# A change to a kernel

A Trainium2 kernel in Tile. Each change is traced through the code before it is run; then its result is given, and at the end why.

## The inputs

The reference program's inputs, by name, type and shape:

~~~text
x: float32 [4, 512, 512]
ctx_2048: float32 [4, 64, 512]
itok_Sx4_0_63: int32 [512, 4]
g_xattn: float32 [2]
g_ffn: float32 [2]
L0_xattn_desc_router: float32 [64, 512]
L0_xattn_W_q: float32 [512, 512]
L0_xattn_b_q: float32 [512]
L0_ffn_gate_w: float32 [32, 512]
L0_ffn_bias: float32 [32]
L0_ffn_w_gate: float32 [32, 256, 512]
L0_ffn_w_up: float32 [32, 256, 512]
L0_ffn_w_down: float32 [32, 512, 256]
L0_ffn_sg: float32 [256, 512]
L0_ffn_su: float32 [256, 512]
L0_ffn_sd: float32 [512, 256]
L1_ffn_router_w: float32 [8, 512]
L1_ffn_gate_w: float32 [8, 512, 352]
L1_ffn_up_w: float32 [8, 512, 352]
L1_ffn_down_w: float32 [8, 352, 512]
L1_ffn_s_gate_w: float32 [512, 704]
L1_ffn_s_gate_b: float32 [704]
L1_ffn_s_up_w: float32 [512, 704]
L1_ffn_s_up_b: float32 [704]
L1_ffn_s_down_w: float32 [704, 512]
L1_ffn_s_down_b: float32 [512]
~~~

## The kernel

This version passes the check below. Parts that the changes do not touch are left out, as marked.

~~~python
import math
from contextlib import ExitStack
import concourse.bass as bass
import concourse.tile as tile
from concourse import mybir
from concourse._compat import with_exitstack
from concourse.masks import make_identity
F32 = mybir.dt.float32
I32 = mybir.dt.int32
AF = mybir.ActivationFunctionType
ALU = mybir.AluOpType
AX = mybir.AxisListType
PSUM = bass.MemoryType.PSUM
DRAM = bass.MemoryType.DRAM
P = 128
B, S, D = 4, 512, 512
T = B * S
NT = T // P
TB = S // P
DC = D // P
N = 64
KSET = 4
HEADS = 16
HD = D // HEADS
E0, K0, I0, CAP = 32, 6, 256, 192
SCALE0 = 1.5
LIMIT0 = 10.0
HC = CAP - P
NT2 = 3 * E0 // 2
NSLOT = E0 * CAP
E1, I1 = 8, 352
# ... lines 32 to 37 stand in the diff
NW = 3
WROW = 2 * DC * I1
IS = [2 * P + P // 2, 3 * P]
GROUPS = [[TB * b + g for b in range(B)] for g in range(TB)]
EARLY = 2
PLACE = {t: (g, j) for g, ts in enumerate(GROUPS) for j, t in enumerate(ts)}
# ... lines 44 to 52 left out
def flamingo_gated(
    ctx: ExitStack,
    tc: tile.TileContext,
    x, xT, ctxs, kblk, vblk, itok, g_xattn, g_ffn,
    descT, w_q, b_q,
    gate0T, bias0, wgu0, wd0, wsgu0, wsd0,
    gate1T, wgu1, wd1, wsgu1a, wsgu1b, wsd1, sgb1, sub1, sdb1,
    out,
):
    nc = tc.nc
    V, A, G, PE = nc.vector, nc.scalar, nc.gpsimd, nc.tensor
    const = ctx.enter_context(tc.tile_pool(name="const", bufs=1))
    dram = ctx.enter_context(tc.tile_pool(name="dram", bufs=1, space=DRAM))
    sm = ctx.enter_context(tc.tile_pool(name="sm", bufs=2))
    work = ctx.enter_context(tc.tile_pool(name="work", bufs=2))
    ps_t = ctx.enter_context(tc.tile_pool(name="ps_t", bufs=2, space=PSUM))
    ps = ctx.enter_context(tc.tile_pool(name="ps", bufs=2, space=PSUM))
    h_dram = dram.tile([T, D + E0], F32, name="h_dram")
    y_dram = dram.tile([NSLOT + P, D], F32, name="y_dram")
    cnt_dram = dram.tile([(NT + 1) * E0, P], F32, name="cnt_dram")
    h4_dram = dram.tile([T, D], F32, name="h4_dram")
    slot_dram = dram.tile([E1 * T, 2], F32, name="slot_dram")
    y4_dram = dram.tile([2 * T, D], F32, name="y4_dram")
    xs = [const.tile([P, D], F32, name=f"x{t}") for t in range(NT)]
# ... lines 77 to 84 left out
    itok_sb = const.tile([P, TB, KSET], I32, name="itok_sb")
# ... lines 86 to 108 left out
    A.activation(gx, gx, AF.Tanh)
    A.activation(gf, gf, AF.Tanh)
    ident = const.tile([P, P], F32, name="ident")
    make_identity(nc, ident)
    ones = const.tile([P, P], F32, name="ones")
    V.memset(ones, 1.0)
    tri = const.tile([P, P], F32, name="tri")
    G.affine_select(
        out=tri, in_=ones, compare_op=ALU.is_gt, fill=0.0, base=0,
# ... lines 118 to 121 left out
    tokid = const.tile([P, NT], I32, name="tokid")
    G.iota(tokid, pattern=[[P, NT]], base=0, channel_multiplier=1)
# ... lines 124 to 132 left out
    G.iota(iota_i, pattern=[[1, N]], base=0, channel_multiplier=0)
# ... lines 134 to 147 left out
    G.iota(expert_i, pattern=[[2, NQ], [0, 3]], base=0, channel_multiplier=0)
# ... lines 149 to 154 left out
    G.iota(zrow_i, pattern=[[-3 * P, NQ], [-2 * P, 2]], base=NSLOT, channel_multiplier=1)
# ... lines 156 to 178 left out
    def exp_parts(e, c, m, q):
        magic = 12582912.0
# ... lines 181 to 208 left out
    before = ExitStack()
    ENG = mybir.EngineType
    before.enter_context(tc.manual_schedule(engines={ENG.PE, ENG.DVE, ENG.Activation}))
# ... lines 212 to 248 left out
    A.activation(mrow, pm, AF.Identity, accum_out=msum)
# ... lines 250 to 267 left out
    PARTS = [[0], [1], [2, 3]]
# ... lines 269 to 291 left out
    def pick1(u):
        na = len(PARTS[u])
        n = B * na
        a = sm12.tile([P, 5, n], F32, name=f"a1_{u}", tag="a1", bufs=2)
# ... lines 296 to 301 left out
        p, a0 = divmod(PARTS[u][0], 2)
# ... lines 303 to 322 left out
    def mix1(u):
# ... lines 324 to 333 left out
        def sums(kk, a):
# ... lines 335 to 362 left out
    def norm2(p):
        nm, ss, va, nb, _ = [norms2[p][:, j, :] for j in range(5)]
# ... lines 365 to 376 left out
    def logits2(p):
# ... lines 378 to 385 left out
        A.copy(lT[: 2 * E0, :], pl[: 2 * E0, :])
# ... lines 387 to 389 left out
        lgs[p] = sm12.tile([P, NP * E0], F32, name=f"lg{p}", tag="lg", bufs=2)
        A.copy(lgs[p], plt.rearrange("p k e -> p (k e)"))
# ... lines 392 to 395 left out
    sel2 = sm12.tile([P, B, TB, E0], F32, name="sel2")
    rows2 = sm12.tile([P, B, TB, E0], F32, name="rows2")
    G.memset(rows2[:, :, 0, :], 0.0)
    def gate2(p):
        lg, (w, u, z, c, m, q, _) = lgs[p], [chain[:, j, :] for j in range(7)]
        V.scalar_tensor_tensor(c, lg, -1.0, lg, ALU.mult, ALU.min)
        exp_parts(u, c, m, q)
        yield
# ... lines 404 to 411 left out
        V.scalar_tensor_tensor(w, lg, 0.0, w, ALU.max, ALU.add)
        yield
# ... lines 414 to 419 left out
        yield
# ... lines 421 to 424 left out
        V.tensor_scalar(
            sel, mr.rearrange("p (k a) e -> p k a e", a=2)[:, :, :, :E0], HIT, None, ALU.is_equal
# ... lines 427 to 432 left out
        yield
# ... lines 434 to 443 left out
        hd = h_dram.rearrange("(k j p) d -> p k j d", j=TB, p=P)
        for a in range(2):
            nc.sync.dma_start(out=hd[:, :, 2 * p + a, D:], in_=wts[:, :, a, :])
    def load_w0(w, wgu_d, wd_d):
        wgu = wbuf[w % NW][:, : 2 * DC * I0].rearrange("p (c i) -> p c i", c=DC)
        wd = wbuf[w % NW][:, 2 * DC * I0 :][:, : I0 // P * D].rearrange("p (c d) -> p c d", d=D)
        nc.sync.dma_start(out=wgu, in_=wgu_d)
        nc.sync.dma_start(out=wd, in_=wd_d)
        return wgu, wd
# ... lines 453 to 457 left out
    def shared0(g, wgu, wd, early):
        it = work.tile([P, I0 // P, S], F32, name=f"it0s_{g}", tag="it")
        for ic in range(I0 // P):
            pg = ps.tile([P, S], F32, name=f"pg0s_{g}_{ic}", tag="g")
            pu = ps.tile([P, S], F32, name=f"pu0s_{g}_{ic}", tag="u")
            for i0, p_ in ((0, pg), (I0, pu)):
                for c in range(DC):
                    PE.matmul(
# ... lines 466 to 471 stand in the diff
                A.mul(it[:, ic, :], pu, gf[:, 0:1])
                G.tensor_tensor(it[:, ic, :], it[:, ic, :], sg, ALU.mult)
                G.tensor_scalar(it[:, ic, :], it[:, ic, :], lim[:, 0:1], lim[:, 1:2], ALU.min, ALU.max)
            else:
                V.scalar_tensor_tensor(it[:, ic, :], sg, gf[:, 0:1], pu, ALU.mult, ALU.mult)
                V.tensor_scalar(it[:, ic, :], it[:, ic, :], lim[:, 0:1], lim[:, 1:2], ALU.min, ALU.max)
            yield
        for j, t in enumerate(GROUPS[g]):
            po = ps.tile([P, D], F32, name=f"po0s_{t}", tag="o")
            if early:
                PE.matmul(po, lhsT=ident, rhs=xs[t], start=True, stop=False)
            for ic in range(I0 // P):
                PE.matmul(
                    po, lhsT=it[:, ic, j * P : (j + 1) * P], rhs=wd[:, ic, :],
                    start=(ic == 0 and not early), stop=(ic == I0 // P - 1),
                )
            if early:
                A.copy(xs[t], po)
            else:
                V.tensor_tensor(xs[t], po, xs[t], ALU.add)
            yield
    def run(steps):
        for _ in steps:
            pass
    ws0 = load_w0(0, wsgu0, wsd0)
# ... lines 497 to 499 left out
    run(pick1(0))
    look1(1)
    next(mix[0])
    next(mix[0])
    score1(1)
    run(pick1(1))
    look1(2)
    next(mix[1])
    next(mix[1])
    pick = pick1(2)
    next(pick)
    norm2(0)
    turn2(0)
    run(pick)
    logits2(0)
    for _ in range(2):
        next(mix[2])
        next(mix[2])
    route0, route1 = gate2(0), gate2(1)
    early0, early1 = [shared0(g, *ws0, True) for g in range(EARLY)]
    next(early0)
    next(route0)
    norm2(1)
    next(early0)
    turn2(1)
    run(route0)
    logits2(1)
    run(early0)
    next(early1)
    next(early1)
    for _ in range(4):
        next(route1)
# ... lines 532 to 537 left out
    V.tensor_tensor(rows2, rows2, upto[:, :B, None, :].to_broadcast([P, B, TB, E0]), ALU.add)
    ptot = ps.tile([P, NT, E0], F32, name="ptot", tag="g")
    prior = rows2.rearrange("p k j e -> p (k j) e")
    PE.matmul(ptot[:, : NT - 1, :], lhsT=ones, rhs=prior[:, 1:, :], start=True, stop=True)
    PE.matmul(ptot[:, NT - 1, :], lhsT=ones, rhs=upto[:, B, :], start=True, stop=True)
    run(route1)
    pcnt = ps.tile([P, B, P], F32, name="pcnt", tag="u")
    for k in range(B):
        PE.matmul(pcnt[:, k, :], lhsT=sel2[:, k, :, :], rhs=tri1, start=True, stop=False)
        PE.matmul(pcnt[:, k, :], lhsT=rows2[:, k, :, :], rhs=ones, start=False, stop=True)
    counts = work.tile([P, B, P], F32, name="counts", tag="row", bufs=NROW)
    A.copy(counts, pcnt)
    nc.sync.dma_start(out=cnt_dram[: NT * E0, :].rearrange("(k p) t -> p k t", p=P), in_=counts)
    ppos = ps.tile([P, NT, E0], F32, name="ppos", tag="o")
    PE.matmul(ppos, lhsT=tri, rhs=sel2.rearrange("p k j e -> p (k j) e"), start=True, stop=False)
    PE.matmul(ppos, lhsT=ones, rhs=prior, start=False, stop=True)
    ended = flat[:, : NT * E0]
# ... lines 555 to 559 left out
    for r, h, s_, p_ in ((0, 0, 0, slice(0, P)), (2, 0, 1, slice(0, P)), (1, 1, 0, slice(0, HC)), (1, 1, 1, slice(HC, P))):
        V.scalar_tensor_tensor(
            lookf[p_, :, r], in_tile[p_, h, s_::2], float(E0), expert[p_, :, r], ALU.mult, ALU.add
        )
    look2 = const.tile([P, NT2], I32, name="look2")
    V.tensor_copy(look2, lookf.rearrange("p q r -> p (q r)"))
    tok2 = const.tile([P, NT2], F32, name="tok2")
    V.scalar_tensor_tensor(
        tok2, lookf.rearrange("p q r -> p (q r)"), float(P // E0), neg4e.rearrange("p q r -> p (q r)"),
# ... lines 569 to 571 left out
    get2 = const.tile([P, NT2], I32, name="get2")
    rows_of = const.tile([P, NT, 8], I32, name="rows_of")
# ... lines 574 to 576 left out
    back_, zrow_ = [
        v.rearrange("p q s -> p (q s)")[:, None, :].to_broadcast([P, NT, E0]) for v in (back, zrow)
    ]
    V.scalar_tensor_tensor(key2, ppos, float(P), back_, ALU.is_ge, ALU.mult)
    V.tensor_tensor(key2, key2, ppos, ALU.subtract)
    V.scalar_tensor_tensor(
        kept2, ppos, float(CAP), sel2.rearrange("p k j e -> p (k j) e"), ALU.is_lt, ALU.mult
# ... lines 584 to 586 left out
    run(early1)
    before.close()
    by_hand = ExitStack()
    by_hand.enter_context(tc.manual_schedule(engines={ENG.PE, ENG.DVE}))
    loop = ExitStack()
    loop.enter_context(tc.manual_schedule(engines={ENG.Pool, ENG.SP}))
    def views4(w):
        wgu = wbuf[w % NW][:, :WROW].rearrange("p (a c i) -> p a c i", a=2, c=DC)
        return wgu, wbuf[w % NW][:, WROW:].rearrange("p (c d) -> p c d", d=D)
    chunks = [(0, P), (P, P), (2 * P, I1 - 2 * P)]
# ... lines 597 to 609 stand in the diff
    def parts0(i):
        q, r = divmod(i, 3)
        if r == 1:
            return [(slice(0, HC), 2 * q), (slice(HC, P), 2 * q + 1)]
        return [(slice(0, P), 2 * q + r // 2)]
    def weights0(i):
        for _, e in parts0(i):
# ... lines 617 to 620 left out
    def find0(k):
        found[k] = work.tile([P, 4, P], F32, name=f"found{k}", tag="xn")
        for j, i in enumerate(FIND[k]):
            G.indirect_dma_start(
                out=found[k][:, j, :],
                out_offset=None,
                in_=cnt_dram[:, :],
                in_offset=bass.IndirectOffsetOnAxis(ap=look2[:, i : i + 1], axis=0),
                bounds_check=(NT + 1) * E0 - 1,
                oob_is_err=False,
            )
            yield
    def count0(k):
# ... lines 634 to 639 left out
        V.tensor_scalar(get2[:, c], tok, float(T - 1), None, ALU.min)
    def get0(i):
        rows0[i] = work.tile([P, D + E0], F32, name=f"xb{i}", tag="row", bufs=NROW)
        G.indirect_dma_start(
            out=rows0[i],
            out_offset=None,
            in_=h_dram[:, :],
            in_offset=bass.IndirectOffsetOnAxis(ap=get2[:, i : i + 1], axis=0),
            bounds_check=T - 1,
            oob_is_err=False,
# ... lines 650 to 653 left out
    def up0(i):
        xbT, xb = xbTs.pop(i), rows0.pop(i)
        gu = ps.tile([P, 2 * I0], F32, name=f"gu{i}", tag="g")
# ... lines 657 to 663 left out
        A.activation(sg[:, :I0], gu[:, :I0], AF.Silu)
# ... lines 665 to 669 left out
    def turn0(i):
        pt = ps.tile([P, I0 // P, P], F32, name=f"ptj{i}", tag="u")
# ... lines 672 to 675 left out
        A.copy(its[i], pt)
    def down0(i):
        it = its.pop(i)
        po = ps.tile([P, D], F32, name=f"pob{i}", tag="o")
# ... lines 680 to 688 left out
    def mean3(b):
        pmn = ps.tile([P, D], F32, name=f"pmn{b}", tag="o")
        h = slice(b % 2 * N, (b % 2 + 1) * N)
        PE.matmul(pmn, lhsT=inv_n[h, :], rhs=ctx_sb[h, b // 2, :], start=True, stop=True)
        for t in range(b * TB, (b + 1) * TB):
            n = N if t % TB == TB - 1 else P
# ... lines 695 to 697 left out
    for k in range(2):
        run(find0(k))
# ... lines 700 to 705 left out
    run(find0(2))
    k2 = sm12.tile([P, NT, 8], F32, name="k2")
    for t in range(NT):
        V.max(out=k2[:, t, :], in_=key2[:, t, :])
    V.tensor_scalar(rows_of, k2, -1.0, zrow[:, 0, 0:1], ALU.mult, ALU.add)
    some = [t for t in range(NT) if FETCH[t] < K0]
# ... lines 712 to 714 left out
    beyond = const.tile([P, 1], I32, name="beyond")
# ... lines 716 to 719 left out
    for i in range(NT2):
# ... lines 721 to 730 left out
        next(find, None)
# ... lines 732 to 734 left out
        elif i + 3 == NT2:
            ws0 = load_w0(1 + E0, wsgu0, wsd0)
        nc.sync.dma_start(out=y_dram[i * P : (i + 1) * P, :], in_=y)
        if i < B:
            mean3(i)
        if i == B:
            pov = ps.tile([P, len(some)], F32, name="pov", tag="o")
            PE.matmul(pov, lhsT=ones, rhs=over, start=True, stop=True)
            n_over = sm12.tile([P, 1], F32, name="n_over")
            V.tensor_reduce(n_over, pov, AX.X, ALU.add)
# ... lines 745 to 751 stand in the diff
    scope3 = ExitStack()
    between = scope3.enter_context(tc.tile_pool(name="between", bufs=1))
    TURN = [2, 0, 3, 1]
    FIRST = [2, 3, 0, 1]
    T2 = 2 * TB
    s4, mr4 = [[c4.tile([P, T2, E1 + 6], F32, name=f"{n}_{i}") for i in range(2)] for n in ("s4", "mr4")]
    v84, rep4 = [[c4.tile([P, T2, 8], F32, name=f"{n}_{i}") for i in range(2)] for n in ("v84", "rep4")]
    sel4 = [c4.tile([P, T2, E1], F32, name=f"sel4_{i}") for i in range(2)]
# ... lines 760 to 762 left out
    prior4 = c4.tile([P, NT + 1, E1], F32, name="prior4")
    G.memset(prior4[:, 0, :], 0.0)
    base_i = c4.tile([P, E1], I32, name="base_i")
    G.iota(base_i, pattern=[[-T, E1]], base=E1 * T, channel_multiplier=0)
    base4 = c4.tile([P, E1], F32, name="base4")
    G.tensor_copy(base4, base_i)
    ent = c4.tile([P, NT, 2, 2], F32, name="ent")
    ent_i = c4.tile([P, NT, 2], I32, name="ent_i")
    for i in range(2):
        for k in range(2):
            g, g2 = TURN[2 * i : 2 * i + 2]
            G.iota(
                ent_i[:, i * T2 : (i + 1) * T2, k].rearrange("p (g j) -> p g j", g=2),
                pattern=[[(g2 - g) * P, 2], [TB * P, TB]], base=1 + k * T + g * P, channel_multiplier=1,
            )
    G.tensor_copy(ent[:, :, :, 0], ent_i)
    cmask = c4.tile([P, N], F32, name="cmask")
    for h in range(2):
        G.affine_select(
            out=cmask[h * N : (h + 1) * N, :], in_=ones[h * N : (h + 1) * N, :N], compare_op=ALU.is_ge,
            fill=0.0, base=0, pattern=[[-1, N]], channel_multiplier=1,
        )
    gate1p = c4.tile([P, DC, 32], F32, name="gate1p")
    G.memset(gate1p, 0.0)
    G.tensor_copy(gate1p[:, :, :E1], gate1_sb)
    fold = c4.tile([P, E1], F32, name="fold")
# ... lines 789 to 791 left out
    tile_i = c4.tile([P, NT4], I32, name="tile_i")
    G.iota(
        tile_i[:, :NTS].rearrange("p (k w) -> p k w", w=NW), pattern=[[1, NTS // NW], [NTS // NW, NW]],
        base=0, channel_multiplier=0,
    )
    G.iota(tile_i[:, NTS:], pattern=[[1, NT4 - NTS]], base=NTS, channel_multiplier=0)
    stats4 = [c4.tile([P, 3, TB], F32, name=f"st4_{g}") for g in range(B)]
    def look4(t):
# ... lines 800 to 802 left out
        A.activation(
            sq, xs[t], AF.Square, bias=stats4[g][:, 1, j : j + 1], accum_out=stats4[g][:, 2, j : j + 1]
        )
    def fetch(t, k):
        yk = between.tile([P, D], F32, name=f"yk{t}_{k}", tag="yk", bufs=NYK)
        G.indirect_dma_start(
            out=yk,
            out_offset=None,
            in_=y_dram[:, :],
            in_offset=bass.IndirectOffsetOnAxis(ap=rows_of[:, t, k : k + 1], axis=0),
            bounds_check=NSLOT + P - 1,
            oob_is_err=False,
        )
        return yk
    def sums4():
        todo = [(t, k) for g in FIRST for t in GROUPS[g] for k in range(FETCH[t])]
        coming = [fetch(*todo[n]) for n in range(NYK)]
        for n, (t, k) in enumerate(todo):
            g, j = PLACE[t]
            if k < FETCH[t] - 1:
                V.tensor_tensor(xs[t], xs[t], coming.pop(0), ALU.add)
            else:
                V.scalar_tensor_tensor(
                    xs[t], xs[t], 1.0, coming.pop(0), ALU.mult, ALU.add, accum_out=stats4[g][:, 0, j : j + 1]
                )
                look4(t)
            if n + NYK < len(todo):
                coming.append(fetch(*todo[n + NYK]))
            yield
    def scales4(g, tag):
        a = sm4.tile([P, 2, TB], F32, name=f"va4_{tag}", tag="va4", bufs=3)
        V.tensor_scalar(a[:, 0, :], stats4[g][:, 2, :], 1.0 / D, EPS, ALU.mult, ALU.add)
        rs = rsqrt(a[:, 0, :], TB, f"ln4_{tag}")
        V.tensor_tensor(a[:, 1, :], stats4[g][:, 1, :], rs, ALU.mult)
        return rs, a[:, 1, :]
    rows4n = {}
# ... lines 839 to 850 stand in the diff
            PE.matmul(pl[32 * c : 32 * c + 32, :], lhsT=gate1p[:, c, :], rhs=lnT[g][:, c, :], start=True, stop=True)
        lT = work.tile([P, S], F32, name=f"lT4_{g}", tag="xn")
        A.copy(lT, pl)
        yield
        pl = ps_t.tile([P, TB, E1], F32, name=f"plt4_{g}", tag="pt")
        for j in range(TB):
            PE.matmul(pl[:, j, :], lhsT=lT[:, j * P : (j + 1) * P], rhs=fold, start=True, stop=True)
        def take():
            i, h = divmod(TURN.index(g), 2)
            h = slice(h * TB, (h + 1) * TB)
            s, v8, rep, mr, sel = [v[i][:, h] for v in (s4, v84, rep4, mr4, sel4)]
            V.tensor_copy(s[:, :, :E1], pl)
            for j in range(TB):
                V.max(out=v8[:, j, :], in_=s[:, j, :E1])
            V.tensor_copy(rep[:, :, :2], v8[:, :, :2])
            for j in range(TB):
                V.match_replace(out=mr[:, j, :], in_to_replace=rep[:, j, :], in_values=s[:, j, :], imm_value=HIT)
            V.tensor_scalar(sel, mr[:, :, :E1], HIT, None, ALU.is_equal)
            n = TURN.index(g) * TB
            for j in range(TB):
                V.tensor_tensor(prior4[:, n + j + 1, :], prior4[:, n + j, :], sel[:, j, :], ALU.add)
        yield take
    def places4(i):
        pos = ps.tile([P, T2, E1], F32, name=f"pos4_{i}", tag="u")
# ... lines 875 to 881 stand in the diff
            key, pos, -1.0, base4[:, None, :].to_broadcast([P, T2, E1]), ALU.mult, ALU.add
        )
        V.tensor_tensor(key, key, sel, ALU.mult)
        k8 = sm4.tile([P, T2, 8], F32, name=f"k84_{i}", tag="k84", bufs=1)
        for j in range(T2):
# ... lines 887 to 921 stand in the diff
    nc.sync.dma_start(out=ub_sb, in_=sub1)
# ... lines 923 to 933 stand in the diff
        for t in some:
            for k in range(FETCH[t], K0):
                V.tensor_tensor(xs[t], xs[t], fetch(t, k), ALU.add)
    by_hand.enter_context(tc.manual_schedule(engines={ENG.PE, ENG.DVE}))
    cneg = c4.tile([P, N], F32, name="cneg")
    V.tensor_scalar(cneg, cmask, 1.0, 10000.0, ALU.subtract, ALU.mult)
    inv_sqrt_hd = 1.0 / math.sqrt(HD)
    queries = []
    def query3():
        rs, nb = scales4(B - 1, "q")
        for j, t in enumerate(GROUPS[B - 1]):
            q = work.tile([P, D], F32, name=f"q{t}", tag="row", bufs=NROW)
            A.activation(q, xs[t], AF.Identity, bias=nb[:, j : j + 1], scale=rs[:, j : j + 1])
            queries.append(q)
    def stage3(pair):
        bs = pairs3[pair]
        last = GROUPS[B - 1][2 * pair : 2 * pair + 2]
        qs = queries[2 * pair : 2 * pair + 2]
        qT2 = work.tile([P, 2, DC, N], F32, name=f"qT{pair}", tag="xnT", bufs=3)
        qTs = [qT2[:, j] for j in range(2)]
        for qT, q, t in zip(qTs, qs, last):
            transposed(qT, q, f"ptq{t}", part=slice(P - N, P))
        yield
        at_, aT_ = [lnT[1 + 2 * pair][:, c : c + 2, :] for c in (0, 2)]
# ... lines 958 to 964 stand in the diff
                for cc in range(2):
                    c = 2 * half + cc
                    PE.matmul(
                        pq[j * N : (j + 1) * N, 4 * cc : 4 * cc + 4, :],
                        lhsT=qTs[j][:, c, :], rhs=kbs[j][:, c, :, :], start=True, stop=True,
                    )
            pqs.append(pq)
        yield
# ... lines 973 to 978 left out
        mx = sm.tile([P, HEADS], F32, name=f"mx{pair}", tag="mx")
        V.tensor_reduce(mx, at, AX.X, ALU.max)
        V.tensor_tensor(at, at, mx[:, :, None].to_broadcast([P, HEADS, N]), ALU.subtract)
        A.activation(at, at, AF.Exp)
        yield
# ... lines 984 to 986 left out
        yield
        for half in range(2):
            pt = ps_t.tile([P, 4, P], F32, name=f"pta{pair}_{half}", tag="pt")
# ... lines 990 to 992 left out
            A.copy(aT[:, 4 * half : 4 * half + 4, :], pt)
        pas = []
        for j, b in enumerate(bs):
            pa = ps.tile([P, D], F32, name=f"pa{b}", tag="o")
            for r in range(HEADS // 2):
                PE.matmul(
                    pa[N:P, r * 2 * HD : (r + 1) * 2 * HD],
                    lhsT=aT[:, r, j * N : (j + 1) * N], rhs=vbs[j][:, r, :, :], start=True, stop=True,
                )
            pas.append(pa)
        yield
        for t, pa in zip(last, pas):
# ... lines 1005 to 1010 left out
        yield
    def shared4(u, w, g, wd2=None):
        wgu, wd = views_s4(u, w)
        it = work.tile([P, 3, S], F32, name=f"it1_{u}_{g}", tag="it")
        for ic in range(3):
            pg = ps.tile([P, S], F32, name=f"pg1_{u}_{g}_{ic}", tag="g")
            pu = ps.tile([P, S], F32, name=f"pu1_{u}_{g}_{ic}", tag="u")
            parts = [(slice(0, P), slice(0, S))]
            if u == 0 and ic == 2:
                parts = [(slice(h * N, (h + 1) * N), slice(h * S // 2, (h + 1) * S // 2)) for h in range(2)]
            n = S // len(parts)
            i = slice(ic * P, min(ic * P + P, IS[u]))
            for a, p_ in enumerate((pg, pu)):
                for c in range(DC):
                    for m, k in parts:
                        PE.matmul(
                            p_[m, :n], lhsT=wgu[:, a, c, i], rhs=lnT[g][:, c, k], start=(c == 0), stop=(c == DC - 1)
                        )
            yield
            sg = work.tile([P, S], F32, name=f"sg1_{u}_{g}_{ic}", tag="sg")
            A.activation(sg[:, :n], pg[:, :n], AF.Silu, bias=gb_sb[:, u, ic : ic + 1])
            V.scalar_tensor_tensor(
                it[:, ic, :n], pu[:, :n], ub_sb[:, u, ic : ic + 1], sg[:, :n], ALU.add, ALU.mult
            )
            yield
        for j in range(TB // 2):
            two = (j, j + TB // 2)
            pos = [ps.tile([P, D], F32, name=f"po1_{u}_{g}_{k}", tag="o") for k in two]
            for po, k in zip(pos, two):
                last = 2 if u == 0 else 3
                for ic in range(last):
                    PE.matmul(
                        po, lhsT=it[:, ic, k * P : (k + 1) * P], rhs=wd[:, ic, :] if ic < 2 else wd2,
                        start=(ic == 0), stop=(ic == 2),
                    )
            if u == 0:
                for h, po in enumerate(pos):
                    h = slice(h * N, (h + 1) * N)
                    PE.matmul(po, lhsT=it[h, 2, j * P : (j + 1) * P], rhs=wd[h, 2, :], start=False, stop=True)
            for po, k in zip(pos, two):
                t = GROUPS[g][k]
                V.scalar_tensor_tensor(xs[t], po, gf[:, 1:2], xs[t], ALU.mult, ALU.add)
# ... lines 1053 to 1193 stand in the diff
            out_offset=None,
            in_=src[:, :],
            in_offset=bass.IndirectOffsetOnAxis(ap=idx, axis=0),
            bounds_check=n - 1,
# ... lines 1198 to 1227 stand in the diff
    nc.sync.dma_start(out=wd2, in_=wsd1[IS[0] + 2 * P :, :])
    half_db = d4.tile([P, D], F32, name="half_db")
    nc.sync.dma_start(out=half_db, in_=sdb1.partition_broadcast(P))
    V.tensor_scalar(half_db, half_db, gf[:, 1:2], 0.5, ALU.mult, ALU.mult)
    xrs, xrTs, xqs, sgs, its = {}, {}, {}, {}, {}
    B4 = P // 32
    def rows4(i):
        xrs[i] = work.tile([P, D], F32, name=f"xr{i}", tag="row", bufs=NROW)
        gather(xrs[i], h4_dram, gat4[:, i : i + 1], T)
    def in4(i):
        xrTs[i] = work.tile([P, DC, P], F32, name=f"xrT{i}", tag="xnT", bufs=3)
        x32 = work.tile([P, DC, B4, 32], F32, name=f"x32_{i}", tag="row", bufs=NROW)
        A.copy(x32, xrs.pop(i).rearrange("p (r c d) -> p c r d", r=B4, c=DC))
        transposed(xrTs[i], x32.rearrange("p c r d -> p (c r d)"), f"ptr{i}")
    def pair_rows4(i):
        rp = d4.tile([P, 2, D], F32, name=f"rp{i}", tag="rp", bufs=3)
        for j in range(2):
            gather(rp[:, j, :], h4_dram, gat4[:, i + j : i + j + 1], T)
# ... lines 1246 to 1259 left out
    def up4(i):
        (wgu, _), xbT = views4(at4[i]), xrTs.pop(i)
        pg = ps.tile([P, I1], F32, name=f"pgr{i}", tag="g")
        pu = ps.tile([P, I1], F32, name=f"pur{i}", tag="u")
        for a, p_ in enumerate((pg, pu)):
            for c in range(DC):
                PE.matmul(p_, lhsT=xbT[:, c, :], rhs=wgu[:, a, c, :], start=(c == 0), stop=(c == DC - 1))
        sg = work.tile([P, 512], F32, name=f"sgr{i}", tag="sg")
        A.activation(sg[:, :I1], pg, AF.Silu)
        V.scalar_tensor_tensor(sg[:, :I1], pu, slots[:, 1, i : i + 1], sg[:, :I1], ALU.mult, ALU.mult)
        sgs[i] = sg
    def turn4(i, tag="it"):
# ... lines 1272 to 1276 left out
        A.copy(it[:, 0:2, :], pt[:, 0:2, :])
        A.copy(it[: I1 - 2 * P, 2, :], pt[: I1 - 2 * P, 2, :])
        its[i] = it
    def down4(i):
        (_, wd), it = views4(at4[i]), its.pop(i)
        po = ps.tile([P, D], F32, name=f"por{i}", tag="o")
        for ic, (i0, ni) in enumerate(chunks):
            PE.matmul(po, lhsT=it[:ni, ic, :], rhs=wd[:ni, ic, :], start=(ic == 0), stop=(ic == 2))
        yr = work.tile([P, D], F32, name=f"yr{i}", tag="row", bufs=NROW)
        V.tensor_tensor(yr, po, half_db, ALU.add)
        d = G.indirect_dma_start(
            out=y4_dram[:, :],
            out_offset=bass.IndirectOffsetOnAxis(ap=put4[:, i : i + 1], axis=0),
            in_=yr,
            in_offset=None,
            bounds_check=2 * T - 1,
            oob_is_err=False,
        )
        tc.declare_no_dep(d.ins, group="y4", reason="rows are distinct")
        tc.add_to_no_dep_group("y4", d.ins)
    after = [shared4(1, W5, g, wd2) for g in range(B)]
# ... lines 1298 to 1300 left out
    in_order = ExitStack()
    in_order.enter_context(tc.manual_schedule(engines={ENG.Activation, ENG.Pool}))
    in4(0)
    up4(0)
    weights4(NW - 1)
# ... lines 1306 to 1308 left out
    turn4(0)
    for i in range(NTS):
        if i + 1 < NTS:
            up4(i + 1)
        if i + 2 < NTS:
            (in4 if i + 2 < BYPE else in4_blocks)(i + 2)
# ... lines 1315 to 1321 stand in the diff
        elif i + NW == NTS:
            load_shared4(1, W5)
        if i + 1 < NTS:
# ... lines 1325 to 1331 stand in the diff
            weights4(i)
            rows4(i)
            in4(i)
            up4(i)
            turn4(i, "xn")
            down4(i)
    for t in [t for ts in GROUPS for t in ts]:
        for k in range(2):
            yr = work.tile([P, D], F32, name=f"y4_{t}_{k}", tag="row", bufs=NROW)
            nc.sync.dma_start(out=yr, in_=y4_dram[k * T + t * P : k * T + (t + 1) * P, :])
            V.tensor_tensor(xs[t], xs[t], yr, ALU.add)
    for steps in after:
        run(steps)
def _host_layout(i):
# ... lines 1346 to 1358 left out
    def beside(g, u):
        return np.concatenate([t(g), t(u)], axis=-1)
    def by_chunk(v):
        v = np.asarray(v)
        v = np.concatenate([v[: IS[0]], v[IS[0] - P // 2 :]])
        return np.ascontiguousarray(v.reshape(2, 3, P).transpose(2, 0, 1))
    def shared1(part):
        return np.stack([k_major(np.asarray(i[f"L1_ffn_s_{n}_w"])[:, part]) for n in ("gate", "up")], axis=1)
    c = np.ascontiguousarray
    ctxs = np.asarray(i["ctx_2048"])
    kblk = np.zeros((B, 4, HD, DC, 4, N), ctxs.dtype)
    vblk = np.zeros((B, 2, N, HEADS // 2, 2, HD), ctxs.dtype)
    for j in range(4):
        kblk[:, j, :, :, j] = ctxs.reshape(B, N, DC, 4, HD)[:, :, :, j].transpose(0, 3, 2, 1)
    for j in range(2):
        vblk[:, j, :, :, j] = ctxs.reshape(B, N, HEADS // 2, 2, HD)[:, :, :, j]
    kblk = kblk.reshape(B, P, DC, 4, N)
    vblk = vblk.reshape(B, P, HEADS // 2, 2, HD)
    return {
        "x": c(np.asarray(i["x"]).reshape(T, D)),
        "xT": c(np.asarray(i["x"]).reshape(B, TB, P, DC, P).transpose(1, 4, 3, 0, 2).reshape(B, P, DC, S)),
        "ctx": c(ctxs),
        "kblk": c(kblk),
        "vblk": c(vblk),
# ... lines 1383 to 1387 left out
        "b_q": c(np.asarray(i["L0_xattn_b_q"]).reshape(DC, P).T),
# ... lines 1389 to 1395 left out
        "wgu1": c(
            np.stack([by_32(i["L1_ffn_gate_w"]), by_32(i["L1_ffn_up_w"])], axis=2).reshape(E1 * P, WROW)
# ... lines 1398 to 1401 left out
        "wsgu1a": shared1(slice(0, IS[0])),
        "wsgu1b": shared1(slice(IS[0], IS[0] + IS[1])),
        "wsd1": c(np.asarray(i["L1_ffn_s_down_w"])),
# ... lines 1405 to 1423 left out
~~~

## The check

Each version is built for the chip and then run in the instruction-level simulator with its race detector on. The run must end, and the outputs must be finite and agree with the reference within bounds. A version can fail by a data race, a semaphore race, a deadlock, NaN or inf, wrong values, a read of memory that it has not written, or a refusal by the build. The simulator fills memory that was never written with NaN and refuses most reads of bytes that still belong to an earlier tile. Tile gives a tile its slot at its first write; tiles of one tag take their slots in the order in which the code first writes them, while other ready work may be reordered; a deadlock over slots is found when the kernel is built. The race detector takes semaphore waits and drains, with what follows from them, as order. Queue order serves between TensorE's matmuls and transposes, except in the row-tile case below; on another engine it does not order a compute instruction's write after an earlier compute instruction's read, whatever the distance. It also counts as data races, when nothing orders them, two engines on one PSUM bank and 32-partition quadrant, reads included; two matmuls from different row tiles of one tiling mode into one bank and quadrant; and two Pool instructions in which different Q7 cores both read or both write the same 16 partitions, the cores being counted from each operand's start partition. A wait on an engine's compute instruction covers its earlier compute instructions. Most reads of SBUF or PSUM bytes last written under another tensor's name are refused, padding included.

## Change 1, to the kernel above

~~~diff
--- before.py
+++ after.py
@@ -32,6 +32,14 @@
 NT4 = (2 * T + E1 * (P - 1)) // P
 NTS = 2 * T // P + E1 // 2
 NCOL4 = E1 * T // P
+ORDER = """
+k*2 e2*2 s*5 e2*2 e2 s e2 s e2 s e2 s s*7
+e3*2 s*2 e3*2 n2*5 e3 s*2 e3 s*2 e3 s*2 e3 s*2
+t2*4 l2 d2 s*5 l2 s*4 d2*2 l2 q s*2 d2*2
+a0 a1 s*2 d2 a0 s*3 a0 d2*2 s*4 d2*2 a0*2 k a1 s*6 a0 s*4 n0*5 t0*4 l0 d0
+a1 l0 s*3 d0 l0 a1 d0 s*4 a1 r0 a1 d0*2 n3*5 r0*4 s*4 d0 s*3 d0 s d0 s d0 s d0 s s*2
+r0*4 t3*4 n1*5 l3 t1*4 l3 l1 l3 l1 d3 l1 r1 d3*2 r1*8 d3*2 p*2 d3*3 p*2 d3*2 p w*2 d1*7 p d1 p*2 d1*2
+"""
 FETCH = [K0] * 9 + [5, 4, 3, 3, 3, 2, 2]
 NROW = 9
 NYK = 7
@@ -466,6 +474,8 @@
                         p_, lhsT=wgu[:, c, i0 + ic * P : i0 + (ic + 1) * P], rhs=lnT[g][:, c, :],
                         start=(c == 0), stop=(c == DC - 1),
                     )
+            if not early:
+                yield
             sg = work.tile([P, 512], F32, name=f"sg0s_{g}_{ic}", tag="sg")
             A.activation(sg, pg, AF.Silu)
             if early:
@@ -597,13 +607,13 @@
     def views_s4(u, w):
         gu, d = wbuf[w % NW][:, : 2 * DC * IS[u]], wbuf[w % NW][:, 2 * DC * IS[u] :]
         return gu.rearrange("p (a c i) -> p a c i", a=2, c=DC), d[:, : (3 - u) * D].rearrange("p (c d) -> p c d", d=D)
-    def load_shared4(u, w):
+    def load_shared4(u, w, q=nc.sync):
         wgu, wd = views_s4(u, w)
-        nc.sync.dma_start(out=wgu, in_=(wsgu1a, wsgu1b)[u])
-        nc.sync.dma_start(out=wd[:, 0:2, :], in_=wsd1[u * IS[0] :, :][: 2 * P, :].rearrange("(c p) d -> p c d", p=P))
+        q.dma_start(out=wgu, in_=(wsgu1a, wsgu1b)[u])
+        q.dma_start(out=wd[:, 0:2, :], in_=wsd1[u * IS[0] :, :][: 2 * P, :].rearrange("(c p) d -> p c d", p=P))
         if u == 0:
             for h in range(2):
-                nc.sync.dma_start(out=wd[h * N : (h + 1) * N, 2, :], in_=wsd1[2 * P : IS[0], :])
+                q.dma_start(out=wd[h * N : (h + 1) * N, 2, :], in_=wsd1[2 * P : IS[0], :])
     W4 = 2 + E0
     W5 = W4 + 1 + NTS
     weights, rows0, xbTs, sgs, its = {}, {}, {}, {}, {}
@@ -745,7 +755,6 @@
             V.tensor_copy(beyond, n_over)
         if i + 1 < NT2:
             turn0(i + 1)
-    load_shared4(0, W4)
     scope12.close()
     c4 = ctx.enter_context(tc.tile_pool(name="c4", bufs=1))
     sm4 = ctx.enter_context(tc.tile_pool(name="sm4", bufs=2))
@@ -839,12 +848,15 @@
     def norm4(g):
         rs, nb = scales4(g, f"d{g}")
         for j, t in enumerate(GROUPS[g]):
+            yield
             rows4n[t] = work.tile([P, D], F32, name=f"xn4_{t}", tag="row", bufs=NROW)
             A.activation(rows4n[t], xs[t], AF.Identity, bias=nb[:, j : j + 1], scale=rs[:, j : j + 1])
             A.dma_start(out=h4_dram[t * P : (t + 1) * P, :], in_=rows4n[t])
+        yield
     def turn_in4(g):
         for t in GROUPS[g]:
             transposed(cols(t), rows4n.pop(t), f"pt4_{t}")
+            yield
     def logits4(g):
         pl = ps.tile([P, S], F32, name=f"pl4_{g}", tag="u")
         for c in range(DC):
@@ -875,7 +887,9 @@
         PE.matmul(pos, lhsT=tri, rhs=sel4[i], start=True, stop=False)
         PE.matmul(pos, lhsT=ones, rhs=prior4[:, i * T2 : (i + 1) * T2, :], start=False, stop=True)
         return pos
-    def route4(i, pos):
+    def route4(i):
+        pos = places4(i)
+        yield
         s, v8, sel = s4[i], v84[i], sel4[i]
         key = sm4.tile([P, T2, E1], F32, name=f"key4_{i}", tag="key4", bufs=1)
         V.scalar_tensor_tensor(
@@ -887,35 +901,38 @@
             V.max(out=k8[:, j, :], in_=key[:, j, :])
         slot = sm4.tile([P, T2, 2], I32, name=f"slot4_{i}", tag="slot4")
         V.tensor_scalar(slot, k8[:, :, 0:2], -1.0, float(E1 * T), ALU.mult, ALU.add)
+        yield
         p = sm4.tile([P, T2, E1], F32, name=f"p4_{i}", tag="p4", bufs=1)
         a = sm4.tile([P, T2, E1], F32, name=f"a4_{i}", tag="a4", bufs=1)
         V.tensor_tensor(a, s[:, :, :E1], v8[:, :, 0:1].to_broadcast([P, T2, E1]), ALU.subtract)
         exp_neg(p.rearrange("p t e -> p (t e)"), a.rearrange("p t e -> p (t e)"), T2 * E1, "d")
+        yield
         V.tensor_tensor(p, p, sel, ALU.mult)
         r = sm4.tile([P, T2], F32, name=f"r4_{i}", tag="r4")
         V.tensor_reduce(r, p, AX.X, ALU.add)
         V.reciprocal(r, r)
         V.tensor_scalar(r, r, gf[:, 1:2], None, ALU.mult)
         V.tensor_tensor(p, p, r[:, :, None].to_broadcast([P, T2, E1]), ALU.mult)
-        tiles = [(g, j) for g in TURN[2 * i : 2 * i + 2] for j in range(TB)]
+        yield
         for k in range(2):
             V.tensor_tensor(a, key, k8[:, :, k : k + 1].to_broadcast([P, T2, E1]), ALU.is_equal)
             V.tensor_tensor(a, a, p, ALU.mult)
             V.tensor_reduce(ent[:, i * T2 : (i + 1) * T2, k, 1], a, AX.X, ALU.add)
-        def scatter():
-            for n in range(T2):
-                for k in range(2):
-                    d = G.indirect_dma_start(
-                        out=slot_dram[:, :],
-                        out_offset=bass.IndirectOffsetOnAxis(ap=slot[:, n, k : k + 1], axis=0),
-                        in_=ent[:, i * T2 + n, k, :],
-                        in_offset=None,
-                        bounds_check=E1 * T - 1,
-                        oob_is_err=False,
-                    )
-                    tc.declare_no_dep(d.ins, group="slot4", reason="slots are distinct")
-                    tc.add_to_no_dep_group("slot4", d.ins)
-        return scatter
+        yield
+        for n in range(T2):
+            for k in range(2):
+                d = G.indirect_dma_start(
+                    out=slot_dram[:, :],
+                    out_offset=bass.IndirectOffsetOnAxis(ap=slot[:, n, k : k + 1], axis=0),
+                    in_=ent[:, i * T2 + n, k, :],
+                    in_offset=None,
+                    bounds_check=E1 * T - 1,
+                    oob_is_err=False,
+                )
+                tc.declare_no_dep(d.ins, group="slot4", reason="slots are distinct")
+                tc.add_to_no_dep_group("slot4", d.ins)
+            if n % 2:
+                yield
     gb_sb = c4.tile([P, 2, 3], F32, name="gb_sb")
     ub_sb = c4.tile([P, 2, 3], F32, name="ub_sb")
     nc.sync.dma_start(out=gb_sb, in_=sgb1)
@@ -923,11 +940,11 @@
     def keys3(b):
         kb = between.tile([P, DC, 4, N], F32, name=f"kb{b}", tag="kb", bufs=2)
         vb = between.tile([P, HEADS // 2, 2, HD], F32, name=f"vb{b}", tag="vb", bufs=2)
-        nc.sync.dma_start(out=kb, in_=kblk[b])
-        nc.sync.dma_start(out=vb, in_=vblk[b])
+        A.dma_start(out=kb, in_=kblk[b])
+        A.dma_start(out=vb, in_=vblk[b])
         return kb, vb
     pairs3 = [(2 * pair, 2 * pair + 1) for pair in range(2)]
-    kv3 = {b: keys3(b) for b in pairs3[0]}
+    kv3 = {}
     loop.close()
     by_hand.close()
     with tc.If(nc.values_load(beyond[0:1, :], min_val=0, max_val=P * NT) > 0):
@@ -958,7 +975,7 @@
         at = at_.rearrange("p c (h k) -> p (c h) k", k=N)
         aT = aT_.rearrange("p c (r m) -> p (c r) m", m=P)
         pqs = []
-        kbs, vbs = zip(*[kv3[b] if b in kv3 else keys3(b) for b in bs])
+        kbs, vbs = zip(*[kv3[b] for b in bs])
         for half in range(2):
             pq = ps.tile([P, 8, N], F32, name=f"pq{pair}_{half}", tag="gu"[half])
             for j, b in enumerate(bs):
@@ -1053,141 +1070,6 @@
                 if u == 1:
                     nc.sync.dma_start(out=out[t * P : (t + 1) * P, :], in_=xs[t])
                 yield
-    queue = ExitStack()
-    queue.enter_context(tc.manual_schedule(engines={ENG.Pool, ENG.Activation}))
-    d0, d1, d2, d3 = dense = [shared4(0, W4, g) for g in range(B)]
-    att0, att1 = [stage3(pair) for pair in range(2)]
-    late2, late3 = [shared0(g, *ws0, False) for g in (2, 3)]
-    sums = sums4()
-    def step(gen, n=1):
-        for _ in range(n):
-            next(gen)
-    def more(n):
-        step(sums, n)
-    step(late2)
-    more(5)
-    step(late2)
-    for _ in range(TB):
-        step(late2)
-        more(1)
-    more(7)
-    step(late3)
-    more(2)
-    step(late3)
-    norm4(2)
-    for _ in range(TB):
-        step(late3)
-        more(2)
-    turn_in4(2)
-    lg2 = logits4(2)
-    step(lg2)
-    step(d2)
-    more(5)
-    take = next(lg2)
-    more(4)
-    step(d2, 2)
-    take()
-    query3()
-    more(2)
-    step(d2, 2)
-    step(att0)
-    step(att1)
-    more(2)
-    step(d2)
-    step(att0)
-    more(3)
-    step(att0)
-    step(d2, 2)
-    more(4)
-    step(d2, 2)
-    step(att0)
-    step(att0)
-    step(att1)
-    more(6)
-    step(att0)
-    more(4)
-    norm4(0)
-    turn_in4(0)
-    lg0 = logits4(0)
-    step(lg0)
-    step(d0)
-    step(att1)
-    take = next(lg0)
-    more(3)
-    step(d0)
-    take()
-    step(att1)
-    step(d0)
-    more(4)
-    step(att1)
-    pos = places4(0)
-    step(att1)
-    step(d0, 2)
-    norm4(3)
-    scatter0 = route4(0, pos)
-    more(4)
-    step(d0)
-    more(3)
-    for _ in range(TB):
-        step(d0)
-        more(1)
-    for _ in sums:
-        pass
-    scatter0()
-    turn_in4(3)
-    norm4(1)
-    lg3, lg1 = logits4(3), logits4(1)
-    step(lg3)
-    turn_in4(1)
-    take = next(lg3)
-    step(lg1)
-    take()
-    take = next(lg1)
-    step(d3)
-    take()
-    pos = places4(1)
-    step(d3, 2)
-    route4(1, pos)()
-    step(d3, 2)
-    total4 = ps.tile([P, E1], F32, name="total4", tag="o")
-    PE.matmul(total4, lhsT=ones, rhs=prior4[:, NT, :], start=True, stop=True)
-    plan = c4.tile([P, 2, E1], F32, name="plan")
-    magic = 12582912.0
-    ntl, first = plan[:, 0, :], plan[:, 1, :]
-    V.tensor_scalar(ntl, total4, 1.0 / P, 0.5 - 1.0 / (2 * P), ALU.mult, ALU.add)
-    V.tensor_scalar(ntl, ntl, magic, magic, ALU.add, ALU.subtract)
-    V.memset(first, 0.0)
-    step(d3, 3)
-    for e in range(1, E1):
-        V.tensor_tensor(first[:, e : e + 1], first[:, e - 1 : e], ntl[:, e - 1 : e], ALU.add)
-    eid = c4.tile([P, NT4], F32, name="eid")
-    same = c4.tile([P, NT4], F32, name="same")
-    tile_f = c4.tile([P, NT4], F32, name="tile_f")
-    tile_c = c4.tile([P, NT4], F32, name="tile_c")
-    V.tensor_copy(tile_f, tile_i)
-    V.tensor_copy(tile_c, tile_i)
-    part_f = c4.tile([P, 1], F32, name="part_f")
-    V.tensor_copy(part_f, tokid[:, 0:1])
-    V.tensor_scalar(eid, tile_f, first[:, 1:2], None, ALU.is_ge)
-    for e in range(2, E1):
-        V.scalar_tensor_tensor(eid, tile_f, first[:, e : e + 1], eid, ALU.is_ge, ALU.add)
-    used_f = c4.tile([P, 1], F32, name="used_f")
-    V.tensor_tensor(used_f, first[:, E1 - 1 :], ntl[:, E1 - 1 :], ALU.add)
-    used = c4.tile([P, 1], I32, name="used")
-    V.tensor_copy(used, used_f)
-    V.memset(same, 0.0)
-    V.tensor_tensor(same[:, NW:NTS], eid[:, NW:NTS], eid[:, : NTS - NW], ALU.is_equal)
-    V.tensor_scalar(eid, eid, float(P), part_f, ALU.mult, ALU.add)
-    wrow = c4.tile([P, NT4], I32, name="wrow")
-    V.scalar_tensor_tensor(wrow, same, float(4 * E1 * P), eid, ALU.mult, ALU.add)
-    run(d3)
-    V.tensor_scalar(ntl, ntl, -1.0, float(T // P), ALU.mult, ALU.add)
-    column, more = tile_f, c4.tile([P, NT4], F32, name="more")
-    for e in range(1, E1):
-        V.tensor_scalar(more, tile_c, first[:, e : e + 1], ntl[:, e - 1 : e], ALU.is_ge, ALU.mult)
-        V.tensor_tensor(column, column, more, ALU.add)
-    pick4 = c4.tile([P, NT4], F32, name="pick4")
-    V.tensor_scalar(pick4, column, part_f, None, ALU.is_equal)
     def gather(out_, src, idx, n):
         G.indirect_dma_start(
             out=out_,
@@ -1198,30 +1080,101 @@
             oob_is_err=False,
         )
     at4 = [W4 + 1 + i if i < NTS else W5 + 1 + (i - NTS) % 2 for i in range(NT4)]
+    wrow, gat4, put4 = [c4.tile([P, NT4], I32, name=n) for n in ("wrow", "gat4", "put4")]
+    used = c4.tile([P, 1], I32, name="used")
+    slots = c4.tile([P, 2, NT4], F32, name="slots")
     def weights4(i):
         wgu, wd = views4(at4[i])
         gather(wgu.rearrange("p a c i -> p (a c i)"), wgu1, wrow[:, i : i + 1], E1 * P)
         gather(wd.rearrange("p c d -> p (c d)"), wd1, wrow[:, i : i + 1], E1 * P)
-    for i in range(NW - 1):
-        weights4(i)
+    def plan4():
+        total4 = ps.tile([P, E1], F32, name="total4", tag="o")
+        PE.matmul(total4, lhsT=ones, rhs=prior4[:, NT, :], start=True, stop=True)
+        yield
+        plan = c4.tile([P, 2, E1], F32, name="plan")
+        magic = 12582912.0
+        ntl, first = plan[:, 0, :], plan[:, 1, :]
+        V.tensor_scalar(ntl, total4, 1.0 / P, 0.5 - 1.0 / (2 * P), ALU.mult, ALU.add)
+        V.tensor_scalar(ntl, ntl, magic, magic, ALU.add, ALU.subtract)
+        V.memset(first, 0.0)
+        for e in range(1, E1):
+            V.tensor_tensor(first[:, e : e + 1], first[:, e - 1 : e], ntl[:, e - 1 : e], ALU.add)
+        yield
+        eid, same, tile_f, tile_c = [c4.tile([P, NT4], F32, name=n) for n in ("eid", "same", "tile_f", "tile_c")]
+        V.tensor_copy(tile_f, tile_i)
+        V.tensor_copy(tile_c, tile_i)
+        part_f = c4.tile([P, 1], F32, name="part_f")
+        V.tensor_copy(part_f, tokid[:, 0:1])
+        V.tensor_scalar(eid, tile_f, first[:, 1:2], None, ALU.is_ge)
+        for e in range(2, E1):
+            V.scalar_tensor_tensor(eid, tile_f, first[:, e : e + 1], eid, ALU.is_ge, ALU.add)
+        yield
+        used_f = c4.tile([P, 1], F32, name="used_f")
+        V.tensor_tensor(used_f, first[:, E1 - 1 :], ntl[:, E1 - 1 :], ALU.add)
+        V.tensor_copy(used, used_f)
+        V.memset(same, 0.0)
+        V.tensor_tensor(same[:, NW:NTS], eid[:, NW:NTS], eid[:, : NTS - NW], ALU.is_equal)
+        V.tensor_scalar(eid, eid, float(P), part_f, ALU.mult, ALU.add)
+        V.scalar_tensor_tensor(wrow, same, float(4 * E1 * P), eid, ALU.mult, ALU.add)
+        yield
+        V.tensor_scalar(ntl, ntl, -1.0, float(T // P), ALU.mult, ALU.add)
+        column, more = tile_f, c4.tile([P, NT4], F32, name="more")
+        for e in range(1, E1):
+            V.tensor_scalar(more, tile_c, first[:, e : e + 1], ntl[:, e - 1 : e], ALU.is_ge, ALU.mult)
+            V.tensor_tensor(column, column, more, ALU.add)
+        pick4 = c4.tile([P, NT4], F32, name="pick4")
+        V.tensor_scalar(pick4, column, part_f, None, ALU.is_equal)
+        yield
+        tab4 = c4.tile([P, P, 2], F32, name="tab4")
+        nc.sync.dma_start(out=tab4, in_=slot_dram.rearrange("(c p) k -> c p k", p=P))
+        pslot = ps.tile([P, 2, NT4], F32, name="pslot", tag="u")
+        for k in range(2):
+            PE.matmul(pslot[:, k, :], lhsT=tab4[:, :, k], rhs=pick4, start=True, stop=True)
+        yield
+        V.tensor_copy(slots, pslot)
+        gatf, putf = column, pick4
+        V.tensor_scalar(gatf, slots[:, 0, :], 1.0, 1.0, ALU.max, ALU.subtract)
+        V.tensor_scalar(putf, gatf, float(T), -float(T), ALU.is_ge, ALU.mult)
+        V.tensor_tensor(gat4, gatf, putf, ALU.add)
+        yield
+        V.tensor_scalar(putf, slots[:, 0, :], 0.0, float(4 * T), ALU.is_equal, ALU.mult)
+        V.scalar_tensor_tensor(put4, slots[:, 0, :], -1.0, putf, ALU.add, ALU.add)
+        yield
+    queue = ExitStack()
+    queue.enter_context(tc.manual_schedule(engines={ENG.Pool, ENG.Activation}))
+    def logs(g):
+        lg = logits4(g)
+        next(lg)
+        yield
+        take = next(lg)
+        yield
+        take()
+        yield
+    def loads():
+        load_shared4(0, W4, A)
+        yield
+        for bs in pairs3:
+            kv3.update({b: keys3(b) for b in bs})
+            yield
+    def first_weights():
+        for i in range(NW - 1):
+            weights4(i)
+            yield
+    def query():
+        query3()
+        yield
+    does = {"s": sums4(), "p": plan4(), "k": loads(), "w": first_weights(), "q": query()}
+    for g in range(B):
+        does |= {f"d{g}": shared4(0, W4, g), f"n{g}": norm4(g), f"t{g}": turn_in4(g), f"l{g}": logs(g)}
+    for i in range(2):
+        does |= {f"a{i}": stage3(i), f"r{i}": route4(i), f"e{i + 2}": shared0(i + 2, *ws0, False)}
+    for what in ORDER.split():
+        what, _, n = what.partition("*")
+        for _ in range(int(n or 1)):
+            next(does[what])
+    for steps in does.values():
+        assert next(steps, None) is None
     queue.close()
-    step(d1, 7)
-    tab4 = c4.tile([P, P, 2], F32, name="tab4")
-    nc.sync.dma_start(out=tab4, in_=slot_dram.rearrange("(c p) k -> c p k", p=P))
-    pslot = ps.tile([P, 2, NT4], F32, name="pslot", tag="u")
-    for k in range(2):
-        PE.matmul(pslot[:, k, :], lhsT=tab4[:, :, k], rhs=pick4, start=True, stop=True)
-    slots = c4.tile([P, 2, NT4], F32, name="slots")
-    V.tensor_copy(slots, pslot)
-    gat4 = c4.tile([P, NT4], I32, name="gat4")
-    put4 = c4.tile([P, NT4], I32, name="put4")
-    gatf, putf = column, pick4
-    V.tensor_scalar(gatf, slots[:, 0, :], 1.0, 1.0, ALU.max, ALU.subtract)
-    V.tensor_scalar(putf, gatf, float(T), -float(T), ALU.is_ge, ALU.mult)
-    V.tensor_tensor(gat4, gatf, putf, ALU.add)
-    V.tensor_scalar(putf, slots[:, 0, :], 0.0, float(4 * T), ALU.is_equal, ALU.mult)
-    V.scalar_tensor_tensor(put4, slots[:, 0, :], -1.0, putf, ALU.add, ALU.add)
-    run(d1)
     scope3.close()
     d4 = ctx.enter_context(tc.tile_pool(name="d4", bufs=1))
     wd2 = d4.tile([P, D], F32, name="wd2")
@@ -1315,7 +1268,7 @@
         if i % 2 == 0 and BYPE + 4 <= i + 6 < NTS:
             pair_rows4(i + 6)
         if i + 1 == NTS:
-            step(after[0])
+            next(after[0])
         down4(i)
         if i + NW < NTS:
             weights4(i + NW)
@@ -1325,7 +1278,8 @@
             turn4(i + 1)
         if i + 3 == BYPE:
             in_order.close()
-    step(after[0], 3)
+    for _ in range(3):
+        next(after[0])
     by_hand.close()
     with tc.If(nc.values_load(used[0:1, :], min_val=0, max_val=NT4) > NTS):
         for i in range(NTS, NT4):
~~~

### Trace

1. The diff, in order.
 - `ORDER`: a schedule string of generator names and repeat counts.
 - `shared0`: one extra `yield` after the gate/up matmuls when not early; `pg` (tag g) and `pu` (tag u) live across it.
 - `load_shared4`: gains a queue argument `q`. Its call for `W4` before `scope12.close()` goes; it returns inside `loads()` on `A`.
 - - `norm4`, `turn_in4`: become generators (tags row, pt).
 - `route4`: takes in `places4` (tag u) and the scatters, with yields between.
 - `keys3`: `kb`, `vb` (bufs=2) are loaded by `A.dma_start`; `kv3` starts empty.
 - The hand-written section becomes `plan4`, `logs`, `loads`, `first_weights`, `query` and the `ORDER` interpreter. `wrow`, `gat4`, `put4`, `used`, `slots` are allocated before it.
 - Tail: `step(after[0])` becomes `next(after[0])`.

2. Does every generator get exactly its steps? The closing `assert next(steps, None) is None` is weak, since a bare `yield` also gives None, so the counts must be done by hand.
 - `s`: one yield per entry of `todo`, 9·6+5+4+3+3+3+2+2 = 76. ORDER lines: 16, 10, 11, 19, 20, total 76.
 - `e2`, `e3`: 2·2+4 = 8 yields; ORDER has 2+2+4 and 2+2+4.
 - `d*`: 3·2 + 2·2 = 10. d2 5+5; d0 1+9; d3 1+2+2+3+2; d1 7+1+2. All 10.
 - `n*`: 4+1 = 5; `t*`: 4; `l*`: 3. ORDER agrees for each g.
 - `r*`: five yields, then one per odd n of 8, so 9. r0 1+4+4, r1 1+8.
 - `a*`: six printed yields; a0 5+1, a1 2+4.
 - `p`: 8; ORDER 2+2+1+1+2. `k`: 3 = 2+1. `w`: 2. `q`: 1.
 No `next` raises StopIteration, and no work is left over.

3. Are statistics taken after the shared expert's addition? `FIRST = [2, 3, 0, 1]` gives 18, 17, 21 and 20 sums. For group 2, tile 2 needs s=6 for its last sum, and its `e2` down step stands at s=5. Tiles 6, 10, 14 are added at s=6, 7, 8, against last sums at 12, 16, 18. For group 3 the downs stand at s=18, 20, 22, 24, against last sums at 24, 30, 33, 35. `n2` comes at s=18, `q` at 35, `n0` at 56, `n1` at 76: each exactly when its group is summed. `n3` follows the sixth `a1`, so the attention has finished with the group 3 tiles. The middle and last trips agree with the first.

4. Is any `xs[t]` changed by a `d` before its norm reads it? `d2` changes xs only from its seventh step, after `n2*5`; d0 after n0, d3 after n3, d1 after n1. The order holds.

5. `stage3` uses `lnT[1]` and `lnT[3]` as scratch. Does anything else need those bytes? `e3` reads `lnT[3]` and ends on line 2, before the first `a1`. `t3` and `t1` stand on line 6, after both attentions. `turn_in4(2)` overwrites `lnT[2]` after `e2` is done. The `take` order is l2, l0, l3, l1, which is `TURN`, so the running `prior4` chain reads only written rows; row 0 is the memset.

6. Who writes the key tiles before `stage3` reads `kv3[b]`? `k*2` loads `W4` and pair 0. The lookup is in the second step of a generator: a0's follows `k*2`, and a1's follows the third `k`. With bufs=2, pair 1 needs pair 0's slots. The last reader, the `vbs` matmuls, is a0's fifth step, and the order is `a0*2 k a1`, with that fifth step just before `k`. So the Activation queue waits on PE work whose own inputs, the `A.copy(aT...)`, are earlier on the same queue. No cycle.

7. Weight buffers, three slots. `ws0` is 33, slot 0; `W4` = 34, slot 1. `weights4(0)`, `(1)` use 35 and 36, slots 2 and 0. Slot 0's readers e2, e3 end on line 2; `w*2` is on line 6. The later `d1*7` reads slot 1 only. All accesses go through the same `wbuf` tiles, so Tile sees each dependence. Loading 34 later, after the `If`, still precedes the first `d2`.

8. PSUM tags with two buffers each: can manual order close a cycle?
 - The new `yield` in `shared0`: `e2*2` and `e3*2` place the reader right after the matmuls.
 - Line 4: a1's `pq` holds one g and one u; `l0` takes a u and its own `A.copy` frees it; `d0` takes one g and one u. Then a1's third step reads its tiles without needing anything later.
 - Line 5: `a1` holds two o tiles. `r0` takes u beside d0's `pu`, two in all. `d0*2` frees one u and takes one. Then `r0*4` reads `pos`. d0's own o tiles start after the sixth `a1` step.
 - Line 6: `r1` beside d3's `pu` is again two u; `total4` is read by the second `p`, before d3's o tiles; d1's seventh step leaves one o tile, and `pslot` is u.
 Demand never passes two, and two live tiles never share a bank. The Trainium skill states that engines meeting on one bank and quadrant collide; here Tile orders accesses to each tile.

9. SBUF tags. Row (9): queries hold four until the first `a0`, `a1`; `n2`'s rows are turned by `t2*4` before `q`; `t3*4` precedes `n1*5`. "it": only one `d` is live at a time. key4, p4, a4 (bufs=1): r0 ends before r1 starts.

10. `plan4`: `total4` reads `prior4[:, NT]` after the last take. `wrow` is written at the fourth `p`, before `w*2`. `tab4` reads `slot_dram` after r1's last scatter; the read is outside the no-dep group, so it waits for the scatters, whose completion the Trainium skill's DMA page makes the only order. `gatf`, `putf` reuse `column`, `pick4` after the matmuls that read `pick4`; Tile tracks that write after read. `gat4`, `put4`, `slots`, `used` keep names, shapes and dtypes.

11. Legality: plain DMA from `A` is HWDGE, which the Trainium skill allows, and casts nothing. Pool touches no PSUM in the moved code. Removed names (`step`, `d0`..`d3`, `more`) have no printed later use. Lines 1298-1300 are left out.

12. Weighing: the riskiest new access is the third `k`, a load into slots of pair 0 from the in-order Activation queue; it is closed by `a0*2 k a1`. The counts match, the PSUM demand fits, and every moved read has its writer before it. The forecast is a pass.

Verdict before the run: it passes the check (chance of passing: 88 in 100).

### Result

The version passed the check.

## Why change 1 passed

A near version deadlocked:

~~~text
DeadlockException: Deadlock detected!
Tile vb2_3765 (needed by I-3767, InstDMACopy from kernel.py::944) is waiting for a slot of tag 'vb' of pool 'between' (bufs=2); all of that tag's slots are held by vb0_3169, vb1_3173.
Tile yk1_3_3857 (needed by I-3860, InstDMACopy from kernel.py::817) is waiting for a slot of tag 'yk' of pool 'between' (bufs=7); all of that tag's slots are held by yk12_0_3816, yk12_1_3821, yk12_2_3826, yk1_0_3831, yk1_1_3836, yk1_2_3841, yk8_5_3747.
If the tiles on a line above must be live at the same time, raise bufs= for their tag or give some of them another tag.
  line 1374, in kernel: with tile.TileContext(nc) as tc:
~~~

From that version to this one:

~~~diff
--- before.py
+++ after.py
@@ -37,5 +37,5 @@
 e3*2 s*2 e3*2 n2*5 e3 s*2 e3 s*2 e3 s*2 e3 s*2
 t2*4 l2 d2 s*5 l2 s*4 d2*2 l2 q s*2 d2*2
-a0 a1 s*2 d2 a0 s*3 a0 d2*2 s*4 d2*2 a0 k a0 a1 s*6 a0 s*4 n0*5 t0*4 l0 d0
+a0 a1 s*2 d2 a0 s*3 a0 d2*2 s*4 d2*2 a0*2 k a1 s*6 a0 s*4 n0*5 t0*4 l0 d0
 a1 l0 s*3 d0 l0 a1 d0 s*4 a1 r0 a1 d0*2 n3*5 r0*4 s*4 d0 s*3 d0 s d0 s d0 s d0 s s*2
 r0*4 t3*4 n1*5 l3 t1*4 l3 l1 l3 l1 d3 l1 r1 d3*2 r1*8 d3*2 p*2 d3*3 p*2 d3*2 p w*2 d1*7 p d1 p*2 d1*2
~~~

The easiest place to break was the third `k` in `ORDER`. It runs `keys3` for pair 1, whose `A.dma_start(out=vb, in_=vblk[b])` needs slots of tag `vb` (bufs=2) still held by vb0 and vb1. Their last readers are the `vbs[j]` matmuls in a0's fifth step. Those need `A.copy(aT[:, 4 * half : 4 * half + 4, :], pt)` from the same step, on the Activation queue that `manual_schedule` keeps in code order.

Here `a0*2 k a1` runs a0's fourth and fifth steps before `k`, so copies and matmuls stand ahead of the load. The near version's `a0 k a0 a1` put the load first: it waited for the matmuls, and their copies waited behind it. The message names the slot side of that: vb2 waiting, vb0 and vb1 holding.

The yk line is likely an effect. After `k` come a0's fifth step, an a1 step and six sums, then a0's sixth step, then the sum that reads yk8_5 and next fetches yk1_3. That step's Vector lines are left out, but they would wait on `pa`. The slot rule comes from the message, the queue order from the code. Tile finds this while building, so the near version gives no program; behaviour on a chip is not run.

The trace in hindsight. Step 6 decided it: it placed "a0's fifth step" before `k` and found the `A.copy` earlier on the same queue, which is the line that separates the two versions. The recounts hold: 76 sums, as 16, 10, 11, 19 and 20 by line; eight `p`, five of them before `w*2`; six steps each for a0 and a1; at most two live u tiles. The six-step count for `stage3` in step 2 and the closing of step 11 rested partly on left-out lines. The pass settles the doubts on slots, step counts and PSUM demand for the checker.

To carry over. When a load into a rotating tag moves onto a compute engine's in-order queue, find the last reader of the tile whose slot it takes, and check that everything this reader needs from that same queue stands ahead of the load.
